# A change to a kernel

A Trainium2 kernel in Tile for eight cores. Each change is traced through the code before it is run; then its result is given, and at the end why.

## The inputs

From the reference program:

~~~python
kernel_name = 'mk_recurrent_d1_jaxref_r8_c731ec'
~~~

The reference program's inputs, by name, type and shape, before any split over the cores:

~~~text
L0_attn_inputs: bfloat16 [32, 256, 128]
L0_attn_Wq: bfloat16 [128, 64]
L0_attn_Wk: bfloat16 [128, 64]
L0_attn_Wg1: bfloat16 [128, 16]
L0_attn_Wg2: bfloat16 [16, 64]
L0_attn_Wv: bfloat16 [128, 128]
L0_attn_Wg: bfloat16 [128, 128]
L0_attn_bg: bfloat16 [128]
L0_attn_Wo: bfloat16 [128, 128]
L0_ffn_router_w: bfloat16 [8, 128]
L0_ffn_w1: bfloat16 [8, 128, 256]
L0_ffn_w2: bfloat16 [8, 256, 128]
~~~

## The kernel

This version passes the check below. Lines that stand in the diff are not repeated here, as marked.

~~~python
import numpy as np
import ml_dtypes
from concourse import mybir, bass
from concourse.libnrt import PhysicalAddress
from concourse.replica_groups import logical_to_physical_core_id, get_dma_mask_from_physical
BF = mybir.dt.bfloat16
F32 = mybir.dt.float32
U32 = mybir.dt.uint32
A = mybir.AluOpType
AF = mybir.ActivationFunctionType
X = mybir.AxisListType.X
NE = 8
LN_EPS = 1e-5
GN_EPS = 1e-5
def input_shard_spec():
    return {"L0_attn_inputs": (("core_a", "core_b", "hbm"), None, None)}
def _constants():
    ident = np.eye(128, dtype=np.float32)
    rep = np.zeros((4, 4, 4, 4, 4, 4, 8), np.float32)
    for k in range(4):
        for h in range(4):
            for c in range(4):
                rep[k, h, c, c, k, h, :] = 1.0
    rep = np.tile(rep.reshape(64, 512), (2, 1))
# ... lines 25 to 287 stand in the diff
~~~

## The check

Each version is built for the chip and then run in the instruction-level simulator with its race detector on. The run must end, and the outputs must be finite and agree with the reference within bounds. A version can fail by a data race, a semaphore race, a deadlock, NaN or inf, wrong values, a read of memory that it has not written, or a refusal by the build. The simulator fills memory that was never written with NaN and refuses most reads of bytes that still belong to an earlier tile. Tile gives a tile its slot at its first write; tiles of one tag take their slots in the order in which the code first writes them, while other ready work may be reordered; a deadlock over slots is found when the kernel is built.

## Change 1, to the kernel above

~~~diff
--- before.py
+++ after.py
@@ -25,263 +25,418 @@
     sel = np.zeros((4, 4, 8, 4, 8), np.float32)
     for h in range(4):
         sel[:, h, :, h, :] = np.eye(8, dtype=np.float32) - 0.125
-    full = np.concatenate([ident, rep, sel.reshape(128, 32)], axis=1)
-    return full.astype(ml_dtypes.bfloat16)
+    ctr = np.eye(128, dtype=np.float32) - 1.0 / 128
+    full = np.concatenate([rep, sel.reshape(128, 32), ctr], axis=1)
+    return ident.astype(ml_dtypes.bfloat16), full.astype(ml_dtypes.bfloat16)
+ORDER = """
+ms1:POOL ms0:POOL xTt0:PE st0:DVE xTt1:PE xTc0:ACT coll:POOL xTc1:ACT st1:DVE pv0:POOL rw1:PE pv2:POOL ln0:ACT
+pv3:POOL pk2:POOL wg1:PE pk0:POOL nb0:DVE wg2:DVE pv:POOL ln1:ACT rw2:DVE xna0:DVE wg3:PE rw3:PE xnb0:ACT
+rw4:DVE pq:POOL nb1:DVE xna1:DVE lg:PE pk3:POOL xnb1:ACT pk1:POOL wg4:DVE xnTt0:PE pv1:POOL r1:DVE r2:DVE
+xnTt1:PE xnTc0:ACT r3:DVE q0m:PE xnTc1:DVE r4:ACT kvm1:PE q0c:ACT r5:DVE dq0s:DMA kg0:PE vc1:ACT qk1m:PE
+ab0:DVE r6:PE kv01:DVE qk1c:ACT kvm2:PE e10:ACT r7:DVE dwd:DMA kg1:PE l10:ACT vc2:ACT v1m:PE gl0:DVE dq0:DMA
+kvm0:PE ab1:ACT v1c:DVE gh0:ACT Z0:PE kv02:DVE d1s:DMA e11:ACT vc0:ACT go0:DVE dwb0:DMA kvm3:PE l11:ACT
+kv00:DVE gm00:PE vc3:ACT gl1:DVE gm03:PE kv03:DVE gh1:ACT sc00:DVE H00:PE tab1:ACT H06:PE dq1:DMA sc03:DVE
+gm02:PE qs00:POOL dv1:DMA G00:ACT dk1:DMA gm01:PE go1:DVE qs03:POOL G06:ACT sc02:DVE H02:PE th0:ACT H05:PE
+sc01:DVE G02:ACT W06:POOL dwb1:DMA gm12:PE gm13:PE gz0:DVE G05:ACT qs01:DVE H01:PE qs02:DVE W02:DVE H03:PE
+G01:ACT gm11:PE W00:DVE G03:ACT W01:POOL W05:DVE H07:PE Y00:PE G07:ACT W03:DVE H10:PE kv11:DVE H04:PE kv12:DVE
+G10:ACT kv10:POOL sc11:DVE Y01:PE G04:ACT H13:PE sc12:DVE Y02:PE qs11:POOL G13:ACT O0:PE kv13:DVE W04:POOL
+Y03:PE sq0:ACT W10:DVE gm10:PE sc13:DVE H16:PE H12:PE sc10:DVE G16:ACT n00:POOL Y04:PE G12:ACT H11:PE qs13:DVE
+qs10:DVE qs12:POOL Y05:PE n10:DVE W16:DVE G11:ACT H14:PE n20:DVE W07:DVE W12:POOL Y06:PE G14:ACT n30:DVE O1:PE
+W11:DVE Y07:PE n40:DVE sq1:ACT W14:DVE H15:PE th20:ACT n50:DVE W13:POOL n01:DVE H17:PE G15:ACT n60:DVE g20:DVE
+Z1:PE G17:ACT n11:DVE n70:DVE Y10:PE n21:DVE n80:DVE n31:DVE gr0:DVE W15:POOL th1:ACT Y11:PE n41:DVE og0:DVE
+tab2:ACT Y12:PE gz1:DVE ot0:PE Y13:PE n51:DVE W17:POOL oc0:ACT n61:DVE n71:DVE Y14:PE n81:DVE gr1:DVE sp0:PE
+Y15:PE sg0:DVE Y16:PE og1:DVE fin0:DVE ot1:PE Y17:PE send0:POOL oc1:ACT si1b:ACT sp1:PE si1a:ACT sg1b:DVE
+sg1a:DVE fin1b:DVE fin1a:DVE send1a:POOL send1:POOL
+""".split()
 def kernel(tc, ins, outs):
     nc = tc.nc
     out = outs[0] if isinstance(outs, (list, tuple)) else outs
     w = {k.replace("L0_attn_", "").replace("L0_ffn_", "f_"): v for k, v in ins.items()}
-    cdram = nc.inline_tensor(_constants(), name="consts")
+    c_id, c_rest = _constants()
+    idram = nc.inline_tensor(c_id, name="ident")
+    cdram = nc.inline_tensor(c_rest, name="consts")
+    PE, V, S_, G, D = nc.tensor, nc.vector, nc.scalar, nc.gpsimd, nc.sync
+    ENG = {"DVE": V, "POOL": G}
     with (
         tc.sbuf_pool(name="sb", bufs=1) as sb,
         tc.sbuf_pool(name="wk", bufs=2) as wk,
         tc.psum_pool(name="ps", bufs=1) as ps,
         tc.tile_pool(name="dr", bufs=1, space=bass.MemoryType.DRAM) as dr,
+        tc.manual_schedule(),
     ):
-        recv = [sb.tile([128, 8, 512], BF, name=f"recv{i}") for i in range(2)]
-        def bank(dt=F32, shape=(128, 512)):
-            return ps.tile(list(shape), dt, name="m", tag="m", bufs=3)
-        nc.scalar.preload_act_table_set("natural_log_exp_and_others")
+        P = {}
+        def bank(key, dt=F32, shape=(128, 512), tag="m", bufs=3):
+            P[key] = ps.tile(list(shape), dt, name=tag, tag=tag, bufs=bufs)
+            return P[key]
+        def T(name, shape, dt=BF):
+            return sb.tile(list(shape), dt, name=name)
+        tord = lambda ap: ap.rearrange("q (p j) -> q j p", j=4)
+        nat = lambda ap: ap.rearrange("q (j p) -> q j p", j=4)
+        h8 = lambda t: t.rearrange("p j (h v) -> p (j h) v", v=8)
+        b8 = lambda ap: ap.unsqueeze(2).to_broadcast([128, 8, 8])
+        flat = lambda t: t.rearrange("p c t -> p (c t)")
+        flat4 = lambda t: t.rearrange("d a b c -> d (a b c)")
+        rows = lambda a: a.rearrange("(r c) t -> r (c t)", c=4)
+        recv = [T(f"recv{i}", (128, 8, 512)) for i in range(2)]
+        fin = [T(f"fin{i}", (128, 4, 128)) for i in range(2)]
+        xt = T("xt", (128, 2, 4, 128))
+        ident = T("ident", (128, 128))
+        cst = T("cst", (128, 672))
+        rep = cst[:, 0:512].rearrange("p (c q) -> p c q", c=4)
+        sel = cst[:, 512:544]
+        ctr = cst[:, 544:672]
+        wkk = T("wkk", (128, 64))
+        wv = T("wv", (128, 128))
+        wq = T("wq", (128, 64))
+        wg1 = T("wg1", (128, 16))
+        wg2 = T("wg2", (16, 64))
+        rw = T("rw", (8, 128))
+        w1s = T("w1s", (128, NE, 256))
+        w2s = T("w2s", (128, NE, 2, 128))
+        wg = T("wg", (128, 128))
+        bg = T("bg", (1, 128))
+        wo = T("wo", (128, 128))
+        ones = T("ones", (1, 128))
+        wkr = T("wkr", (128, 4, 4, 4, 8))
+        wvr = T("wvr", (128, 4, 4, 4, 8))
+        wqkp = T("wqkp", (128, 2, 64))
+        wvp = T("wvp", (128, 128))
+        st = T("st", (128, 8, 6), F32)
+        mv = T("mv", (128, 8, 2), F32)
+        rstd = T("rstd", (128, 8), F32)
+        nb = T("nb", (128, 8), F32)
+        lnv = T("lnv", (128, 8), F32)
+        xn = T("xn", (128, 2, 4, 128))
+        xT = T("xT", (128, 2, 512))
+        xnT = T("xnT", (128, 2, 512))
+        rwT = T("rwT", (128, 8))
+        rT = T("rT", (128, 2, 8))
+        wg1T = T("wg1T", (16, 128))
+        w12 = T("w12", (128, 64))
+        ab = [T(f"ab{u}", (128, 256), F32) for u in range(2)]
+        gl = [T(f"gl{u}", (128, 256), F32) for u in range(2)]
+        gf = [T(f"gf{u}", (128, 256), F32) for u in range(2)]
+        ghi = [T(f"ghi{u}", (128, 256)) for u in range(2)]
+        glo = [T(f"glo{u}", (128, 256)) for u in range(2)]
+        ls = T("ls", (128, 8, 8), F32)
+        mx = T("mx", (128, 8, 8), F32)
+        le = T("le", (128, 8, 8), F32)
+        dd = T("dd", (128, 8), F32)
+        wr = T("wr", (128, 2, 8, 4))
+        wT = T("wT", (64, 128))
+        wb = T("wb", (128, 2, 8, 512))
+        vr0 = T("vr0", (128, 4, 512))
+        vr1 = T("vr1", (128, 4, 512))
+        kr = [T(f"kr{u}", (128, 4, 512)) for u in range(2)]
+        qr = [T(f"qr{u}", (128, 4, 512)) for u in range(2)]
+        qkv = T("qkv", (128, 3, 512))
+        S = [T(f"S{u}", (128, 4, 512)) for u in range(2)]
+        hb = {}
+        sq = [T(f"sq{u}", (128, 4, 128), F32) for u in range(2)]
+        sqa = T("sqa", (128, 64, 4), F32)
+        sqb = T("sqb", (128, 64, 2), F32)
+        th = [T(f"th{u}", (128, 4, 128)) for u in range(2)]
+        gz = [T(f"gz{u}", (128, 4, 128)) for u in range(2)]
+        gr = [T(f"gr{u}", (128, 4, 128)) for u in range(2)]
+        og = [T(f"og{u}", (128, 4, 128)) for u in range(2)]
+        ogT = [T(f"ogT{u}", (128, 4, 128)) for u in range(2)]
+        nv = [T(f"nv{u}", (128, 64), F32) for u in range(2)]
+        nr = [T(f"nr{u}", (128, 64), F32) for u in range(2)]
+        na = [T(f"na{u}", (128, 64), F32) for u in range(2)]
+        npp = [T(f"np{u}", (128, 64), F32) for u in range(2)]
+        th2 = T("th2", (128, 4, 128), F32)
+        g2 = [T(f"g2{u}", (128, 4, 128), F32) for u in range(2)]
+        sg = [T(f"sg{u}", (128, 4, 128)) for u in range(2)]
+        d0 = dr.tile([64, 512], BF, name="d0")
+        d1 = dr.tile([2, 128, 512], BF, name="d1")
+        wd = dr.tile([64, 128], BF, name="wd")
         xs = w["inputs"].rearrange("(u s) l d -> u (s l) d", u=2)
-        xt = sb.tile([128, 2, 4, 128], BF, name="xt")
-        cst = sb.tile([128, 672], BF, name="cst")
         for u in range(2):
-            nc.sync.dma_start(out=xt[:, u], in_=xs[u].rearrange("(p j) d -> p j d", j=4))
-        nc.scalar.dma_start(out=cst[:], in_=cdram[:, :])
-        ident = cst[:, 0:128]
-        rep = cst[:, 128:640].rearrange("p (c q) -> p c q", c=4)
-        sel = cst[:, 640:672]
-        rw = sb.tile([8, 128], BF, name="rw")
-        nc.scalar.dma_start(out=rw[:], in_=w["f_router_w"][:, :])
-        wqk = sb.tile([128, 128], BF, name="wqk")
-        nc.sync.dma_start(out=wqk[:, 0:64], in_=w["Wq"][:, :])
-        nc.sync.dma_start(out=wqk[:, 64:128], in_=w["Wk"][:, :])
-        wg1 = sb.tile([128, 16], BF, name="wg1")
-        nc.scalar.dma_start(out=wg1[:], in_=w["Wg1"][:, :])
-        wg2 = sb.tile([16, 64], BF, name="wg2")
-        nc.scalar.dma_start(out=wg2[:], in_=w["Wg2"][:, :])
-        wv = sb.tile([128, 128], BF, name="wv")
-        nc.sync.dma_start(out=wv[:], in_=w["Wv"][:, :])
-        w1s = sb.tile([128, NE, 256], BF, name="w1s")
-        w2s = sb.tile([128, NE, 2, 128], BF, name="w2s")
-        nc.sync.dma_start(out=w1s[:], in_=w["f_w1"].rearrange("e d f -> d e f"))
-        nc.scalar.dma_start(out=w2s[:], in_=w["f_w2"].rearrange("e (p i) d -> p e i d", i=2))
-        wg = sb.tile([128, 128], BF, name="wg")
-        nc.gpsimd.dma_start(out=wg[:], in_=w["Wg"][:, :])
-        bg = sb.tile([1, 128], BF, name="bg")
-        nc.gpsimd.dma_start(out=bg[:], in_=w["bg"][:].unsqueeze(0))
-        wo = sb.tile([128, 128], BF, name="wo")
-        nc.gpsimd.dma_start(out=wo[:], in_=w["Wo"][:, :])
-        wqkp = sb.tile([128, 2, 64], BF, name="wqkp")
-        wg2p = sb.tile([16, 64], BF, name="wg2p")
-        wvp = sb.tile([128, 128], BF, name="wvp")
-        for i in range(2):
-            nc.gpsimd.tensor_copy(wqkp[:, i].rearrange("d (k s) -> d k s", k=4), wqk[:, i * 64:i * 64 + 64].rearrange("d (s k) -> d k s", k=4))
-        nc.gpsimd.tensor_copy(wg2p[:].rearrange("d (k s) -> d k s", k=4), wg2[:].rearrange("d (s k) -> d k s", k=4))
-        for h in range(4):
-            nc.gpsimd.tensor_copy(wvp[:, h * 32:h * 32 + 32].rearrange("d (v c) -> d v c", c=4), wv[:, h * 32:h * 32 + 32].rearrange("d (c v) -> d v c", c=4))
-        ones = sb.tile([1, 128], BF, name="ones")
-        nc.vector.memset(ones[:], 1.0)
+            D.dma_start(out=xt[:, u], in_=xs[u].rearrange("(p j) d -> p j d", j=4))
+        S_.dma_start(out=ident[:], in_=idram[:, :])
+        S_.dma_start(out=cst[:], in_=cdram[:, :])
+        S_.preload_act_table_set("natural_log_exp_and_others")
+        G.dma_start(out=wkk[:], in_=w["Wk"][:, :])
+        G.dma_start(out=wv[:], in_=w["Wv"][:, :])
+        D.dma_start(out=rw[:], in_=w["f_router_w"][:, :])
+        D.dma_start(out=wg1[:], in_=w["Wg1"][:, :])
+        D.dma_start(out=wg2[:], in_=w["Wg2"][:, :])
+        D.dma_start(out=wq[:], in_=w["Wq"][:, :])
+        D.dma_start(out=w1s[:], in_=w["f_w1"].rearrange("e d f -> d e f"))
+        D.dma_start(out=wg[:], in_=w["Wg"][:, :])
+        D.dma_start(out=bg[:], in_=w["bg"][:].unsqueeze(0))
+        D.dma_start(out=wo[:], in_=w["Wo"][:, :])
+        D.dma_start(out=w2s[:], in_=w["f_w2"].rearrange("e (p i) d -> p e i d", i=2))
+        V.memset(ones[:], 1.0)
+        X_ = {}
+        def step(*names):
+            def deco(f):
+                for n in names:
+                    X_[n] = f
+                return f
+            return deco
+        def transposes(key, src):
+            tp = bank(key, BF, (128, 4, 128))
+            for j in range(4):
+                PE.transpose(tp[:, j], src[:, j], ident[:])
+        def evac(e, dst, src, scale=1.0):
+            if e == "ACT":
+                S_.activation(dst, src, AF.Copy, scale=scale)
+            elif scale == 1.0:
+                V.tensor_copy(dst, src)
+            else:
+                V.tensor_scalar(dst, src, scale, None, A.mult)
+        k4 = wkk[:].rearrange("d (h c k) -> d c k h", h=4, c=4)
+        v4 = wv[:].rearrange("d (h c v) -> d c h v", h=4, c=4)
+        for c in range(4):
+            X_[f"pk{c}"] = lambda e, c=c: G.tensor_copy(wkr[:, c], k4[:, c].unsqueeze(3).to_broadcast([128, 4, 4, 8]))
+            X_[f"pv{c}"] = lambda e, c=c: G.tensor_copy(wvr[:, c], v4[:, c].unsqueeze(1).to_broadcast([128, 4, 4, 8]))
+        @step("pq")
+        def _(e):
+            for i, t in enumerate((wq, wkk)):
+                G.tensor_copy(wqkp[:, i].rearrange("d (k s) -> d k s", k=4), t[:].rearrange("d (s k) -> d k s", k=4))
+        @step("pv")
+        def _(e):
+            for h in range(4):
+                G.tensor_copy(wvp[:, h * 32:h * 32 + 32].rearrange("d (v c) -> d v c", c=4), wv[:, h * 32:h * 32 + 32].rearrange("d (c v) -> d v c", c=4))
         for u in range(2):
-            nc.gpsimd.memset(recv[u][:].bitcast(U32), 0)
-        with tc.collective(replica_groups=[list(range(8))], shared_outs=[r[:] for r in recv], sems=2) as cc:
-            rsum = sb.tile([8, 1], F32, name="rsum")
-            nc.vector.reduce_sum(rsum[:], rw[:], axis=X)
-            nc.vector.tensor_scalar(rsum[:], rsum[:], 1.0 / 128, None, A.mult)
-            rwc = sb.tile([8, 128], F32, name="rwc")
-            nc.vector.tensor_scalar(rwc[:], rw[:], rsum[:], None, A.subtract)
-            rhl = sb.tile([8, 2, 128], BF, name="rhl")
-            nc.vector.tensor_copy(rhl[:, 0], rwc[:])
-            nc.vector.tensor_tensor(rhl[:, 1], rwc[:], rhl[:, 0], A.subtract)
-            rT = sb.tile([128, 2, 8], BF, name="rT")
-            tp = bank(BF, (128, 2, 8))
-            for i in range(2):
-                nc.tensor.transpose(tp[:, i], rhl[:, i], ident[0:8, 0:8])
-            nc.vector.tensor_copy(rT[:], tp[:])
-            st = sb.tile([128, 8, 6], F32, name="st")
-            mv = sb.tile([128, 8, 2], F32, name="mv")
-            rstd = sb.tile([128, 8], F32, name="rstd")
-            lnv = sb.tile([128, 8], F32, name="lnv")
-            xn = sb.tile([128, 2, 4, 128], BF, name="xn")
-            xT = sb.tile([128, 2, 512], BF, name="xT")
-            xnT = sb.tile([128, 2, 512], BF, name="xnT")
-            lg = bank(F32, (128, 8, 8))
+            X_[f"xTt{u}"] = lambda e, u=u: transposes(f"xT{u}", xt[:, u])
+            X_[f"xTc{u}"] = lambda e, u=u: evac(e, xT[:, u].rearrange("p (j t) -> p j t", j=4), P[f"xT{u}"][:])
+            X_[f"xnTt{u}"] = lambda e, u=u: transposes(f"xnT{u}", xn[:, u])
+            X_[f"xnTc{u}"] = lambda e, u=u: evac(e, xnT[:, u].rearrange("p (j t) -> p j t", j=4), P[f"xnT{u}"][:])
+            def f_st(e, u=u):
+                for j in range(4):
+                    V.bn_stats(st[:, u * 4 + j], xt[:, u, j])
+                for j in range(4):
+                    V.bn_aggr(mv[:, u * 4 + j], st[:, u * 4 + j])
+            X_[f"st{u}"] = f_st
+            def f_ln(e, u=u):
+                s4 = slice(u * 4, u * 4 + 4)
+                S_.activation(lnv[:, s4], mv[:, s4, 1], AF.Ln, bias=LN_EPS)
+                S_.activation(rstd[:, s4], lnv[:, s4], AF.Exp, scale=-0.5)
+            X_[f"ln{u}"] = f_ln
+            def f_nb(e, u=u):
+                s2 = slice(u * 4 + 2, u * 4 + 4)
+                V.scalar_tensor_tensor(nb[:, s2], mv[:, s2, 0], -1.0, rstd[:, s2], A.mult, A.mult)
+            X_[f"nb{u}"] = f_nb
+            def f_xna(e, u=u):
+                for j in (0, 1):
+                    k = u * 4 + j
+                    V.tensor_scalar(xn[:, u, j], xt[:, u, j], mv[:, k, 0:1], rstd[:, k:k + 1], A.subtract, A.mult)
+            X_[f"xna{u}"] = f_xna
+            def f_xnb(e, u=u):
+                for j in (2, 3):
+                    k = u * 4 + j
+                    if e == "ACT":
+                        S_.activation(xn[:, u, j], xt[:, u, j], AF.Identity, bias=nb[:, k:k + 1], scale=rstd[:, k:k + 1])
+                    else:
+                        ENG[e].tensor_scalar(xn[:, u, j], xt[:, u, j], rstd[:, k:k + 1], nb[:, k:k + 1], A.mult, A.add)
+            X_[f"xnb{u}"] = f_xnb
+            def f_kg(e, u=u):
+                kg = bank(f"kg{u}", F32, (128, 256))
+                xsq = xnT[:, u].rearrange("d (j s p) -> d s j p", j=4, s=2)
+                for s in range(2):
+                    PE.matmul(kg[s * 64:(s + 1) * 64], w12[:], xsq[:, s], start=True, stop=True)
+            X_[f"kg{u}"] = f_kg
+            def f_ab(e, u=u):
+                if e == "ACT":
+                    S_.activation(ab[u][:], P[f"kg{u}"][:], AF.Abs)
+                else:
+                    V.tensor_scalar(ab[u][:].bitcast(U32), P[f"kg{u}"][:].bitcast(U32), 0x7FFFFFFF, None, A.bitwise_and)
+            X_[f"ab{u}"] = f_ab
+            X_[f"e1{u}"] = lambda e, u=u: S_.activation(ab[u][:], ab[u][:], AF.Exp, scale=-1.0)
+            X_[f"l1{u}"] = lambda e, u=u: S_.activation(ab[u][:], ab[u][:], AF.Ln, bias=1.0)
+            def f_gl(e, u=u):
+                V.scalar_tensor_tensor(tord(gl[u][:]), nat(P[f"kg{u}"][:]), 0.0, nat(ab[u][:]), A.min, A.subtract)
+                V.memset(gl[u][:, 0:1], -1e6)
+            X_[f"gl{u}"] = f_gl
+            def f_gh(e, u=u):
+                S_.activation(ghi[u][:], gl[u][:], AF.Exp, scale=1.0 / 16)
+                S_.activation(gf[u][:], gl[u][:], AF.Exp, scale=1.0 / 16)
+            X_[f"gh{u}"] = f_gh
+            X_[f"go{u}"] = lambda e, u=u: V.tensor_tensor(glo[u][:], gf[u][:], ghi[u][:], A.subtract)
+        X_["rw1"] = lambda e: PE.transpose(bank("rw1", BF, (128, 8))[:], rw[:], ident[0:8, 0:8])
+        X_["rw2"] = lambda e: V.tensor_copy(rwT[:], P["rw1"][:])
+        X_["rw3"] = lambda e: PE.matmul(bank("rw3", F32, (128, 8))[:], ctr, rwT[:], start=True, stop=True)
+        @step("rw4")
+        def _(e):
+            V.tensor_copy(rT[:, 0], P["rw3"][:])
+            V.tensor_tensor(rT[:, 1], P["rw3"][:], rT[:, 0], A.subtract)
+        X_["wg1"] = lambda e: PE.transpose(bank("wg1", BF, (16, 128))[:], wg1[:], ident[:])
+        X_["wg2"] = lambda e: V.tensor_copy(wg1T[:], P["wg1"][:])
+        X_["wg3"] = lambda e: PE.matmul(bank("wg3", F32, (128, 64))[:], wg1T[:], wg2[:], start=True, stop=True)
+        X_["wg4"] = lambda e: V.tensor_copy(w12[:].rearrange("d (k s) -> d k s", k=4), P["wg3"][:].rearrange("d (s k) -> d k s", k=4))
+        @step("lg")
+        def _(e):
+            lg = bank("lg", F32, (128, 8, 8), "y", 1)
             for u in range(2):
                 for j in range(4):
-                    nc.vector.bn_stats(st[:, u * 4 + j], xt[:, u, j])
-                    nc.vector.bn_aggr(mv[:, u * 4 + j], st[:, u * 4 + j])
-                sl = slice(u * 4, u * 4 + 4)
-                nc.scalar.activation(lnv[:, sl], mv[:, sl, 1], AF.Ln, bias=LN_EPS)
-                nc.scalar.activation(rstd[:, sl], lnv[:, sl], AF.Exp, scale=-0.5)
-                for j in range(4):
-                    k = u * 4 + j
-                    nc.vector.tensor_scalar(xn[:, u, j], xt[:, u, j], mv[:, k, 0:1], rstd[:, k:k + 1], A.subtract, A.mult)
-                tp = bank(BF, (128, 4, 128))
-                for j in range(4):
-                    nc.tensor.transpose(tp[:, j], xt[:, u, j], ident)
-                nc.scalar.copy(xT[:, u], tp[:].rearrange("p j t -> p (j t)"))
-                tp = bank(BF, (128, 4, 128))
-                for j in range(4):
-                    nc.tensor.transpose(tp[:, j], xn[:, u, j], ident)
-                nc.scalar.copy(xnT[:, u], tp[:].rearrange("p j t -> p (j t)"))
-            for u in range(2):
-                for j in range(4):
                     for i in range(2):
-                        nc.tensor.matmul(lg[:, u * 4 + j], xT[:, u, j * 128:(j + 1) * 128], rT[:, i], start=(u == 0 and j == 0 and i == 0), stop=(i == 1), skip_group_check=True)
-            kg = bank()
-            g1 = sb.tile([16, 2, 512], BF, name="g1")
-            for u in range(2):
-                p1 = bank()
-                nc.tensor.matmul(p1[0:16], wg1[:], xnT[:, u], start=True, stop=True)
-                nc.scalar.copy(g1[:, u], p1[0:16])
-            for u in range(2):
-                nc.tensor.matmul(kg[u * 64:(u + 1) * 64], wg2p[:], g1[:, u], start=True, stop=True)
-            ab = sb.tile([128, 512], F32, name="ab")
-            gf = sb.tile([128, 512], F32, name="gf")
-            nc.scalar.activation(ab[:], kg[:], AF.Abs)
-            nc.scalar.activation(ab[:], ab[:], AF.Exp, scale=-1.0)
-            nc.scalar.activation(ab[:], ab[:], AF.Ln, bias=1.0)
-            nc.vector.scalar_tensor_tensor(gf[:], kg[:], 0.0, ab[:], A.min, A.subtract)
-            nc.scalar.activation(gf[:], gf[:], AF.Exp, scale=1.0 / 16)
-            ghi = sb.tile([128, 512], BF, name="ghi")
-            glo = sb.tile([128, 512], BF, name="glo")
-            tord = lambda ap: ap.rearrange("q (p j) -> q j p", j=4)
-            nat = lambda ap: ap.rearrange("q (j p) -> q j p", j=4)
-            nc.gpsimd.tensor_copy(tord(ghi[:]), nat(gf[:]))
-            nc.gpsimd.tensor_tensor(tord(glo[:]), nat(gf[:]), tord(ghi[:]), A.subtract)
-            for t in (ghi, glo):
-                nc.gpsimd.memset(t[:, 0:512:256], 0.0)
-            rq = []
-            for u in range(2):
-                qkv = sb.tile([128, 2, 512], BF, name=f"qkv{u}")
-                for i in range(2):
-                    p = bank()
-                    nc.tensor.matmul(p[:], wqkp[:].rearrange("d i f -> d (i f)") if i == 0 else wvp[:], xnT[:, u], start=True, stop=True)
-                    nc.scalar.activation(tord(qkv[:, i]), nat(p[:]), AF.Copy, scale=1.0 if i == 0 else 0.5)
-                d = dr.tile([2, 128, 512], BF, name=f"qkvd{u}")
-                nc.sync.dma_start(out=d[:].rearrange("i p t -> p i t"), in_=qkv[:])
-                qr = sb.tile([128, 4, 512], BF, name=f"qr{u}")
-                kr = sb.tile([128, 4, 512], BF, name=f"kr{u}")
-                vr = sb.tile([128, 4, 512], BF, name=f"vr{u}")
-                flat = lambda t: t[:].rearrange("p c t -> p (c t)")
-                nc.sync.dma_start(out=flat(kr), in_=d[0, 64:128].rearrange("(r c) t -> r (c t)", c=4).unsqueeze(1).to_broadcast([16, 8, 2048]))
-                nc.sync.dma_start(out=flat(vr), in_=d[1].rearrange("(r c) t -> r (c t)", c=4).unsqueeze(0).to_broadcast([4, 32, 2048]))
-                nc.sync.dma_start(out=flat(qr), in_=d[0, 0:64].rearrange("(r c) t -> r (c t)", c=4).unsqueeze(1).to_broadcast([16, 8, 2048]))
-                rq.append((qr, kr, vr))
-            ls = sb.tile([128, 8, 8], F32, name="ls")
-            b8 = lambda ap: ap.unsqueeze(2).to_broadcast([128, 8, 8])
-            nc.vector.tensor_tensor(ls[:], lg[:], b8(rstd[:]), A.mult)
-            mx = sb.tile([128, 8, 8], F32, name="mx")
+                        PE.matmul(lg[:, u * 4 + j], xT[:, u, j * 128:(j + 1) * 128], rT[:, i], start=(u == 0 and j == 0 and i == 0), stop=(i == 1), skip_group_check=True)
+        X_["r1"] = lambda e: V.tensor_tensor(ls[:], P["lg"][:], b8(rstd[:]), A.mult)
+        @step("r2")
+        def _(e):
             for k in range(8):
-                nc.vector.max(mx[:, k], ls[:, k])
-            dd = sb.tile([128, 8], F32, name="dd")
-            nc.vector.tensor_tensor(dd[:], mx[:, :, 1], mx[:, :, 0], A.subtract)
-            nc.scalar.activation(dd[:], dd[:], AF.Exp)
-            nc.vector.tensor_scalar(dd[:], dd[:], 1.0, None, A.add)
-            nc.vector.reciprocal(dd[:], dd[:])
-            le = sb.tile([128, 8, 8], F32, name="le")
-            nc.vector.tensor_tensor(le[:], ls[:], b8(mx[:, :, 0]), A.subtract)
-            nc.scalar.activation(le[:], le[:], AF.Exp)
-            nc.scalar.preload_act_table_set("gelu_and_others")
-            nc.vector.tensor_tensor(ls[:], ls[:], b8(mx[:, :, 1]), A.is_ge)
-            nc.vector.tensor_tensor(ls[:], ls[:], b8(dd[:]), A.mult)
-            wr = sb.tile([128, 2, 8, 4], BF, name="wr")
-            nc.vector.tensor_tensor(wr[:].rearrange("p u e j -> p u j e"), le[:].rearrange("p (u j) e -> p u j e", u=2),
-                                    ls[:].rearrange("p (u j) e -> p u j e", u=2), A.mult)
-            tp = bank(BF, (64, 128))
-            nc.tensor.transpose(tp[:], wr[:].rearrange("p u e j -> p (u e j)"), ident)
-            wT = sb.tile([64, 128], BF, name="wT")
-            nc.vector.tensor_copy(wT[:], tp[:])
-            wd = dr.tile([64, 128], BF, name="wd")
-            nc.scalar.dma_start(out=wd[:], in_=wT[:])
-            wb = sb.tile([128, 2, 8, 512], BF, name="wb")
-            for u in range(2):
-                nc.scalar.dma_start(out=wb[:, u].rearrange("p e t -> p (e t)"),
-                                    in_=wd[u * 32:(u + 1) * 32].rearrange("r p -> (r p)").partition_broadcast(128))
-            for u in range(2):
-                qr, kr, vr = rq[u]
-                nc.vector.tensor_tensor(kr[:], kr[:], vr[:], A.mult)
-                S = sb.tile([128, 4, 512], BF, name=f"S{u}")
-                for c in range(4):
-                    gp = bank()
-                    nc.tensor.matmul(gp[:], rep[u * 64:u * 64 + 64, c], ghi[u * 64:u * 64 + 64, :], start=True, stop=False)
-                    nc.tensor.matmul(gp[:], rep[u * 64:u * 64 + 64, c], glo[u * 64:u * 64 + 64, :], start=False, stop=True)
-                    nc.vector.tensor_tensor_scan(S[:, c], gp[:], kr[:, c], 0.0, A.mult, A.add)
-                    nc.vector.tensor_tensor(S[:, c], S[:, c], qr[:, c], A.mult)
-                yp = ps.tile([128, 4, 128], F32, name="yp", tag="y", bufs=1)
-                for e in range(NE):
-                    hp = ps.tile([128, 2, 512], F32, name="hp", tag="h", bufs=2)
+                V.max(mx[:, k], ls[:, k])
+        @step("r3")
+        def _(e):
+            V.tensor_tensor(dd[:], mx[:, :, 1], mx[:, :, 0], A.subtract)
+            V.tensor_tensor(le[:], ls[:], b8(mx[:, :, 0]), A.subtract)
+        @step("r4")
+        def _(e):
+            S_.activation(dd[:], dd[:], AF.Exp)
+            S_.activation(le[:], le[:], AF.Exp)
+        @step("r5")
+        def _(e):
+            V.tensor_scalar(dd[:], dd[:], 1.0, None, A.add)
+            V.tensor_tensor(ls[:], ls[:], b8(mx[:, :, 1]), A.is_ge)
+            V.reciprocal(dd[:], dd[:])
+            V.tensor_tensor(ls[:], ls[:], le[:], A.mult)
+            V.tensor_tensor(wr[:].rearrange("p u e j -> p u j e"), ls[:].rearrange("p (u j) e -> p u j e", u=2),
+                            b8(dd[:]).rearrange("p (u j) e -> p u j e", u=2), A.mult)
+        X_["r6"] = lambda e: PE.transpose(bank("r6", BF, (64, 128))[:], wr[:].rearrange("p u e j -> p (u e j)"), ident[:])
+        X_["r7"] = lambda e: V.tensor_copy(wT[:], P["r6"][:])
+        X_["dwd"] = lambda e: D.dma_start(out=wd[:], in_=wT[:])
+        for u in range(2):
+            X_[f"dwb{u}"] = lambda e, u=u: D.dma_start(out=wb[:, u].rearrange("p e t -> p (e t)"),
+                                                      in_=wd[u * 32:(u + 1) * 32].rearrange("r p -> (r p)").partition_broadcast(128))
+        for c in range(4):
+            def f_kvm(e, c=c):
+                p = bank(f"kv{c}", F32, (128, 2, 512), "h", 2)
+                PE.matmul(p[:, 1], flat4(wvr[:, c]), xnT[:, 0], start=True, stop=True)
+                PE.matmul(p[:, 0], flat4(wkr[:, c]), xnT[:, 0], start=True, stop=True)
+            X_[f"kvm{c}"] = f_kvm
+            X_[f"vc{c}"] = lambda e, c=c: S_.activation(vr0[:, c], P[f"kv{c}"][:, 1], AF.Copy, scale=0.5)
+            X_[f"kv0{c}"] = lambda e, c=c: V.tensor_tensor(tord(kr[0][:, c]), nat(P[f"kv{c}"][:, 0]), nat(vr0[:, c]), A.mult)
+            X_[f"kv1{c}"] = lambda e, c=c: ENG[e].tensor_tensor(kr[1][:, c], kr[1][:, c], vr1[:, c], A.mult)
+        X_["q0m"] = lambda e: PE.matmul(bank("q0", F32, (64, 512))[:], wqkp[:, 0], xnT[:, 0], start=True, stop=True)
+        X_["q0c"] = lambda e: evac(e, tord(qkv[0:64, 0]), nat(P["q0"][:]))
+        X_["dq0s"] = lambda e: D.dma_start(out=d0[:], in_=qkv[0:64, 0])
+        X_["dq0"] = lambda e: D.dma_start(out=flat(qr[0]), in_=rows(d0[:]).unsqueeze(1).to_broadcast([16, 8, 2048]))
+        X_["qk1m"] = lambda e: PE.matmul(bank("qk1")[:], wqkp[:].rearrange("d i f -> d (i f)"), xnT[:, 1], start=True, stop=True)
+        X_["qk1c"] = lambda e: evac(e, tord(qkv[:, 1]), nat(P["qk1"][:]))
+        X_["v1m"] = lambda e: PE.matmul(bank("v1")[:], wvp[:], xnT[:, 1], start=True, stop=True)
+        X_["v1c"] = lambda e: evac(e, tord(qkv[:, 2]), nat(P["v1"][:]), 0.5)
+        X_["d1s"] = lambda e: D.dma_start(out=d1[:].rearrange("i p t -> p i t"), in_=qkv[:, 1:3])
+        X_["dk1"] = lambda e: D.dma_start(out=flat(kr[1]), in_=rows(d1[0, 64:128]).unsqueeze(1).to_broadcast([16, 8, 2048]))
+        X_["dv1"] = lambda e: D.dma_start(out=flat(vr1), in_=rows(d1[1]).unsqueeze(0).to_broadcast([4, 32, 2048]))
+        X_["dq1"] = lambda e: D.dma_start(out=flat(qr[1]), in_=rows(d1[0, 0:64]).unsqueeze(1).to_broadcast([16, 8, 2048]))
+        X_["tab1"] = lambda e: S_.preload_act_table_set("gelu_and_others")
+        X_["tab2"] = lambda e: S_.preload_act_table_set("silu_and_others")
+        for u in range(2):
+            for c in range(4):
+                def f_gm(e, u=u, c=c):
+                    gp = bank(f"g{u}{c}")
+                    for s in range(2):
+                        r = slice(s * 64, (s + 1) * 64)
+                        for i, t in enumerate((ghi, glo)):
+                            PE.matmul(gp[:, s * 256:(s + 1) * 256], rep[r, c], t[u][r], start=(s == 0 and i == 0), stop=(i == 1), skip_group_check=True)
+                X_[f"gm{u}{c}"] = f_gm
+                X_[f"sc{u}{c}"] = lambda e, u=u, c=c: V.tensor_tensor_scan(S[u][:, c], P[f"g{u}{c}"][:], kr[u][:, c], 0.0, A.mult, A.add)
+                X_[f"qs{u}{c}"] = lambda e, u=u, c=c: ENG[e].tensor_tensor(S[u][:, c], S[u][:, c], qr[u][:, c], A.mult)
+            for x in range(NE):
+                def f_H(e, u=u, x=x):
+                    hp = bank(f"h{u}{x}", F32, (128, 2, 512), "h", 2)
                     for i in range(2):
-                        nc.tensor.matmul(hp[:, i], w1s[:, e, i::2], xnT[:, u], start=True, stop=True)
-                    hb = wk.tile([128, 2, 512], BF, name="hb", bufs=8)
-                    nc.scalar.activation(hb[:], hp[:], AF.Gelu)
-                    nc.vector.tensor_tensor(hb[:], hb[:], wb[:, u, e].unsqueeze(1).to_broadcast([128, 2, 512]), A.mult)
+                        PE.matmul(hp[:, i], w1s[:, x, i::2], xnT[:, u], start=True, stop=True)
+                X_[f"H{u}{x}"] = f_H
+                def f_G(e, u=u, x=x):
+                    hb[u, x] = T(f"hb{u}{x}", (128, 2, 512))
+                    S_.activation(hb[u, x][:], P[f"h{u}{x}"][:], AF.Gelu)
+                X_[f"G{u}{x}"] = f_G
+                X_[f"W{u}{x}"] = lambda e, u=u, x=x: ENG[e].tensor_tensor(
+                    hb[u, x][:], hb[u, x][:], wb[:, u, x].unsqueeze(1).to_broadcast([128, 2, 512]), A.mult)
+                def f_Y(e, u=u, x=x):
+                    if x == 0:
+                        bank(f"y{u}", F32, (128, 4, 128), "y", 1)
                     for i in range(2):
                         for j in range(4):
-                            nc.tensor.matmul(yp[:, j], hb[:, i, j * 128:(j + 1) * 128], w2s[:, e, i], start=(e == 0 and i == 0 and j == 0), stop=(e == NE - 1 and i == 1), skip_group_check=True)
-                op = bank(F32, (128, 4, 128))
+                            PE.matmul(P[f"y{u}"][:, j], hb[u, x][:, i, j * 128:(j + 1) * 128], w2s[:, x, i], start=(x == 0 and i == 0 and j == 0), stop=(x == NE - 1 and i == 1), skip_group_check=True)
+                X_[f"Y{u}{x}"] = f_Y
+            def f_O(e, u=u):
+                op = bank(f"o{u}", F32, (128, 4, 128))
                 for j in range(4):
                     for c in range(4):
-                        nc.tensor.matmul(op[:, j].rearrange("p (h c v) -> p c h v", h=4, c=4)[:, c], S[:, c, j::4], sel, start=(j == 0 and c == 0), stop=True, skip_group_check=True)
-                zp = bank(F32, (128, 4, 128))
-                for j in range(4):
-                    nc.tensor.matmul(zp[:, j], xnT[:, u, j * 128:(j + 1) * 128], wg[:], start=(j == 0), stop=False, skip_group_check=True)
-                    nc.tensor.matmul(zp[:, j], ones[:], bg[:], start=False, stop=True, skip_group_check=True)
-                th = wk.tile([128, 4, 128], BF, name="th")
-                nc.scalar.activation(th[:], zp[:], AF.Tanh, scale=0.5)
-                gz = wk.tile([128, 4, 128], BF, name="gz")
-                nc.vector.scalar_tensor_tensor(gz[:], th[:], 1.0, zp[:], A.add, A.mult)
-                sq = wk.tile([128, 4, 128], F32, name="sq")
-                nc.scalar.activation(sq[:], op[:], AF.Square)
-                v = wk.tile([128, 64], F32, name="v")
-                nc.vector.tensor_reduce(v[:], sq[:].rearrange("p j (h v) -> p (j h) v", v=8), X, A.add)
-                nc.vector.tensor_scalar(v[:], v[:], 8 * GN_EPS, None, A.add)
-                r = wk.tile([128, 64], F32, name="r")
-                nc.vector.tensor_scalar(r[:].bitcast(U32), v[:].bitcast(U32), 1, 0xFFFFFFFF, A.logical_shift_right, A.bitwise_xor)
-                nc.vector.tensor_scalar_add_int(r[:].bitcast(U32), r[:].bitcast(U32), 0x5F3759DF + 1)
-                nc.vector.tensor_scalar(v[:], v[:], -0.5, None, A.mult)
-                a = wk.tile([128, 64], F32, name="a")
-                for it in range(3):
-                    f = 1.0 if it < 2 else 8 ** 0.5 / 4
-                    nc.vector.tensor_tensor(a[:], r[:], r[:], A.mult)
-                    nc.vector.scalar_tensor_tensor(a[:], a[:], f, v[:], A.mult, A.mult)
-                    nc.vector.scalar_tensor_tensor(r[:], a[:], 1.5 * f, r[:], A.add, A.mult)
-                gr = wk.tile([128, 4, 128], BF, name="gr")
-                nc.gpsimd.tensor_tensor(gr[:].rearrange("p j (h v) -> p (j h) v", v=8), gz[:].rearrange("p j (h v) -> p (j h) v", v=8),
-                                        r[:].unsqueeze(2).to_broadcast([128, 64, 8]), A.mult)
-                og = wk.tile([128, 4, 128], BF, name="og")
-                nc.vector.tensor_tensor(og[:], op[:], gr[:], A.mult)
-                tp = bank(BF, (128, 4, 128))
-                for j in range(4):
-                    nc.tensor.transpose(tp[:, j], og[:, j], ident)
-                ogT = wk.tile([128, 4, 128], BF, name="ogT")
-                nc.scalar.copy(ogT[:], tp[:])
-                sp = bank(F32, (128, 4, 128))
-                for j in range(4):
-                    nc.tensor.matmul(sp[:, j], ogT[:, j], wo[:], start=(j == 0), stop=True, skip_group_check=True)
-                th2 = wk.tile([128, 4, 128], F32, name="th2")
-                nc.scalar.activation(th2[:], yp[:], AF.Tanh, scale=0.5)
-                g2 = wk.tile([128, 4, 128], F32, name="g2")
-                nc.vector.scalar_tensor_tensor(g2[:], th2[:], 1.0, yp[:], A.add, A.mult)
-                sg = wk.tile([128, 4, 128], BF, name="sg")
-                nc.vector.tensor_tensor(sg[:], sp[:], g2[:], A.mult)
-                fin = sb.tile([128, 512], BF, name=f"fin{u}")
-                nc.vector.tensor_tensor(fin[:], sg[:].rearrange("p j d -> p (j d)"), xt[:, u].rearrange("p j d -> p (j d)"), A.add)
-                for arm in tc.SwitchCoreId([mybir.EngineType.Pool]):
-                    rank = arm.logical % 8
-                    root = arm.logical - rank
-                    dphys = logical_to_physical_core_id(root, arm.node_id_4)
-                    if rank == 0:
-                        cc.wait_entry_barrier(synchronizes=[recv[u][:]])
-                        tot = 0
-                        for s in range(1, 8):
-                            sphys = logical_to_physical_core_id(root + s, arm.node_id_4)
-                            tot += bin(get_dma_mask_from_physical(sphys, dphys)).count("1")
-                        cc.wait_inc(cc.sems[u], tot, acquire=[recv[u][:]])
-                    else:
-                        pa = PhysicalAddress.from_phys(dphys, node_id=arm.node_id_4)
-                        cc.remote_dma(recv[u][:, rank, :], fin[:], remote_sem=cc.sems[u], pid=pa.pnc, routing_id=pa.rid,
-                                      dma_engine_mask=get_dma_mask_from_physical(int(arm) % 128, dphys))
-                o = out.rearrange("(r u s) l d -> u r (s l d)", r=8, u=2)[u]
-                nc.sync.dma_start(out=o[0].rearrange("(p f) -> p f", p=128), in_=fin[:])
-                nc.sync.dma_start(out=o[1:8].rearrange("r (p f) -> p r f", p=128), in_=recv[u][:, 1:8])
+                        PE.matmul(op[:, j].rearrange("p (h c v) -> p c h v", h=4, c=4)[:, c], S[u][:, c, j::4], sel, start=(j == 0 and c == 0), stop=True, skip_group_check=True)
+            X_[f"O{u}"] = f_O
+            X_[f"sq{u}"] = lambda e, u=u: S_.activation(sq[u][:], P[f"o{u}"][:], AF.Square)
+            def f_Z(e, u=u):
+                zp = bank(f"z{u}", F32, (128, 4, 128))
+                PE.matmul(zp[:], ones[:], bg[:].unsqueeze(1).to_broadcast([1, 4, 128]), start=True, stop=False, skip_group_check=True)
+                for j in range(4):
+                    PE.matmul(zp[:, j], xnT[:, u, j * 128:(j + 1) * 128], wg[:], start=False, stop=True, skip_group_check=True)
+            X_[f"Z{u}"] = f_Z
+            X_[f"th{u}"] = lambda e, u=u: S_.activation(th[u][:], P[f"z{u}"][:], AF.Tanh, scale=0.5)
+            X_[f"gz{u}"] = lambda e, u=u: V.scalar_tensor_tensor(gz[u][:], th[u][:], 1.0, P[f"z{u}"][:], A.add, A.mult)
+            def f_n0(e, u=u):
+                s = h8(sq[u])
+                if e == "DVE":
+                    V.tensor_reduce(nv[u][:], s, X, A.add)
+                else:
+                    G.tensor_tensor(sqa[:], s[:, :, 0:4], s[:, :, 4:8], A.add)
+                    G.tensor_tensor(sqb[:], sqa[:, :, 0:2], sqa[:, :, 2:4], A.add)
+                    G.tensor_tensor(nv[u][:], sqb[:, :, 0], sqb[:, :, 1], A.add)
+            X_[f"n0{u}"] = f_n0
+            f = 8 ** 0.5 / (4, 2)[u]
+            U = lambda t: t[:].bitcast(U32)
+            X_[f"n1{u}"] = lambda e, u=u: V.tensor_scalar(nv[u][:], nv[u][:], 8 * GN_EPS, None, A.add)
+            X_[f"n2{u}"] = lambda e, u=u: V.tensor_scalar(U(nr[u]), U(nv[u]), 1, 0xFFFFFFFF, A.logical_shift_right, A.bitwise_xor)
+            X_[f"n3{u}"] = lambda e, u=u: V.tensor_scalar_add_int(U(nr[u]), U(nr[u]), 0x5F3759DF + 1)
+            X_[f"n4{u}"] = lambda e, u=u: V.tensor_tensor(na[u][:], nr[u][:], nr[u][:], A.mult)
+            X_[f"n5{u}"] = lambda e, u=u: V.tensor_tensor(na[u][:], na[u][:], nv[u][:], A.mult)
+            X_[f"n6{u}"] = lambda e, u=u, f=f: V.tensor_scalar(npp[u][:], na[u][:], 0.375 * f, -1.25 * f, A.mult, A.add)
+            X_[f"n7{u}"] = lambda e, u=u: V.tensor_tensor(npp[u][:], npp[u][:], na[u][:], A.mult)
+            X_[f"n8{u}"] = lambda e, u=u, f=f: V.scalar_tensor_tensor(nr[u][:], npp[u][:], 1.875 * f, nr[u][:], A.add, A.mult)
+            X_[f"gr{u}"] = lambda e, u=u: ENG[e].tensor_tensor(h8(gr[u]), h8(gz[u]), nr[u][:].unsqueeze(2).to_broadcast([128, 64, 8]), A.mult)
+            X_[f"og{u}"] = lambda e, u=u: V.tensor_tensor(og[u][:], P[f"o{u}"][:], gr[u][:], A.mult)
+            X_[f"ot{u}"] = lambda e, u=u: transposes(f"ot{u}", og[u])
+            X_[f"oc{u}"] = lambda e, u=u: evac(e, ogT[u][:], P[f"ot{u}"][:])
+            def f_sp(e, u=u):
+                sp = bank(f"sp{u}", F32, (128, 4, 128))
+                for j in range(4):
+                    PE.matmul(sp[:, j], ogT[u][:, j], wo[:], start=(j == 0), stop=True, skip_group_check=True)
+            X_[f"sp{u}"] = f_sp
+        X_["th20"] = lambda e: S_.activation(th2[:], P["y0"][:], AF.Tanh, scale=0.5)
+        X_["g20"] = lambda e: V.scalar_tensor_tensor(g2[0][:], th2[:], 1.0, P["y0"][:], A.add, A.mult)
+        X_["sg0"] = lambda e: V.tensor_tensor(sg[0][:], P["sp0"][:], g2[0][:], A.mult)
+        X_["fin0"] = lambda e: ENG[e].tensor_tensor(fin[0][:], sg[0][:], xt[:, 0], A.add)
+        for i, x in enumerate("ab"):
+            js = slice(2 * i, 2 * i + 2)
+            X_[f"si1{x}"] = lambda e, js=js: S_.activation(g2[1][:, js], P["y1"][:, js], AF.Silu)
+            X_[f"sg1{x}"] = lambda e, js=js: V.tensor_tensor(sg[1][:, js], P["sp1"][:, js], g2[1][:, js], A.mult)
+            X_[f"fin1{x}"] = lambda e, js=js: V.tensor_tensor(fin[1][:, js], sg[1][:, js], xt[:, 1, js], A.add)
+        X_["ms0"] = lambda e: G.memset(recv[0][:].bitcast(U32), 0)
+        X_["ms1"] = lambda e: G.memset(recv[1][:].bitcast(U32), 0)
+        orr = out.rearrange("(r u s) l d -> u r (s l d)", r=8, u=2)
+        cc = None
+        def send(n, u, js):
+            src = fin[u][:, js].rearrange("p j d -> p (j d)")
+            cols = slice(js.start * 128, js.stop * 128)
+            for arm in tc.SwitchCoreId([mybir.EngineType.Pool]):
+                rank = arm.logical % 8
+                root = arm.logical - rank
+                dphys = logical_to_physical_core_id(root, arm.node_id_4)
+                if rank == 0:
+                    if n == 0:
+                        cc.wait_entry_barrier(synchronizes=[r[:] for r in recv])
+                    tot = 0
+                    for s in range(1, 8):
+                        sphys = logical_to_physical_core_id(root + s, arm.node_id_4)
+                        tot += bin(get_dma_mask_from_physical(sphys, dphys)).count("1")
+                    cc.wait_inc(cc.sems[n], tot, acquire=[recv[u][:, :, cols]])
+                else:
+                    pa = PhysicalAddress.from_phys(dphys, node_id=arm.node_id_4)
+                    cc.remote_dma(recv[u][:, rank, cols], src, remote_sem=cc.sems[n], pid=pa.pnc, routing_id=pa.rid,
+                                  dma_engine_mask=get_dma_mask_from_physical(int(arm) % 128, dphys))
+            D.dma_start(out=orr[u][0].rearrange("(p f) -> p f", p=128)[:, cols], in_=src)
+            D.dma_start(out=orr[u][1:8].rearrange("r (p f) -> p r f", p=128)[:, :, cols], in_=recv[u][:, 1:8, cols])
+        X_["send0"] = lambda e: send(0, 0, slice(0, 4))
+        X_["send1a"] = lambda e: send(1, 1, slice(0, 2))
+        X_["send1"] = lambda e: send(2, 1, slice(2, 4))
+        names = [s.split(":") for s in ORDER]
+        cut = [n for n, _ in names].index("coll")
+        for n, e in names[:cut]:
+            X_[n](e)
+        with tc.collective(replica_groups=[list(range(8))], shared_outs=[r[:] for r in recv], sems=3) as cc:
+            for n, e in names[cut + 1:]:
+                X_[n](e)
~~~

### Trace

1. Hunks in order.
 - `_constants` returns two tensors: `ident`, and 672 columns of `rep`, `sel` and the new `ctr`.
 - `ORDER` plus `tc.manual_schedule()` fix the order of named steps.
 - SBUF becomes single-buffer tiles; hb becomes sixteen tiles.
 - PSUM stays at `m` 3 banks, `h` 2x2 and `y` 1, 8 in all; `lg` moves to `y`.
 - Router centring runs on PE through `ctr`, and Wg1·Wg2 is folded into `w12`.
 - Gates are re-laid as [128,256] per u, with s on partitions.
 - K and V for u=0 come from PE replication (`wkr`, `wvr`); u=1 still goes through DRAM `d1`.
 - rsqrt becomes one cubic step; u=1 uses Silu.
 - Sends become three, with `sems=3`.

2. Constants. `rep` is 512 columns, `sel` 32 and `ctr` 128, so 672 matches `cst`. 127/128 and -1/128 are exact in bf16. `rw3` gives ctr.T @ rwT, the centred router weight, and `rw4` splits it into a high and a low part. The values agree with the removed subtraction.

3. Tag `m`: can an allocation come before a release it needs? Trip by trip: xT0 and xT1 are freed by `xTc0`/`xTc1` before `rw1`. kg0, qk1 and r6 make three; `qk1c` and `r7` precede `kg1`. Then kg0, kg1 and v1 make three; `gl0` and `v1c` precede `Z0`. At `gm00`: kg1, z0, g00; `gl1` stands before `gm03`. At `gm01`: z0, g02, g01, since sc00 and sc03 are past. `gm12`, `gm13` join z0; `gz0` precedes `gm11`. `O0` follows sc11 and sc12, and `gm10` makes g13, o0, g10. At `Z1`: o0, o1, z1; `og0` and `gz1` precede `ot0`. Never more than three are live. Slots come from a free pool, so kg0 outliving qk1 does not block.

4. Tag `h`, two slots: kv1 is freed by `kv01` before `kvm2`; kv2 and kv0 are live until `kv02`, before `kvm3`; `kv00` and `kv03` precede `H00`. Middle: H01 and H03 follow G02 and G05; H10 and H04 follow G03 and G07. Last: H15 and H17 follow G11 and G14. Tag `y`: `r1` reads lg before `Y00`; `g20` precedes `Y10`. A slot cycle is not formed.

5. Does each read follow its producer? `pk1`/`pv1` precede `kvm1`, `pq` precedes `q0m`, `pv` precedes `v1m`, and `wg4` precedes `kg0`. `dwd` precedes `dwb0`, which precedes `W06`; `dwb1` precedes `W02` and every u=1 weight step. `qk1c` and `v1c` precede `d1s`, then `dq1`, `dv1`, `dk1`, then `kv11`. qs00..qs03 precede `O0`, and qs10..qs13 precede `O1`. W10..W17 each precede the same-numbered Y. No unwritten bytes turn up.

6. Gate layout. `"d (j s p) -> d s j p"` gives 4x64 columns per s, and `kg[s * 64:(s + 1) * 64]` writes separate quadrants, so each `start=True` clears only its own. `tord`/`nat` with 256 columns order time as 4p+j, one sequence of 256 per s. `V.memset(gl[u][:, 0:1], -1e6)` yields exp(-62500)=0 at the first column of both sequences, replacing the removed zero memset. It follows the write it overlaps on DVE, and Tile records that dependency.

7. PSUM sharing in `f_gm`. For s=0 lhsT is on partitions 0-63, for s=1 on 64-127; both write `gp[:, s * 256:(s + 1) * 256]`, all 128 partitions of one bank. Bits: the single start at s=0,i=0 clears the bank; s=1,i=0 finds clear bits and overwrites; i=1 adds. The sums are right.

8. Is there a collision in that bank? The old code used one 64-row group per bank. The Trainium skill says TensorE writes from different row tiles into one bank and quadrant can collide, and that software must keep them apart. Tile gives two TensorE instructions queue order only, so nothing printed separates the s=0,i=1 and s=1,i=0 matmuls beyond the PE queue. The skill's in-order completion of matmuls does not stop overlap of streaming. This is a genuine hazard on the chip. Whether the race detector treats two writes of one in-order engine to disjoint columns as a conflict is not settled by the printed lines. The item stays open.

9. K/V for u=0: `wkr[:, c]` has column (k,h,v), and wkk is read as (h c k). The u=1 path stores (k,h,c) rows and repeats each 8 times, the same partition map. `wvr` is (k,h,v) against rows (h v) repeated 4 times, and 0.5 is kept in `vc` and `v1c`. `kv0` has one PSUM input.

10. Engine legality: the POOL compute steps (ms, pk, pv, pq, qs, W, kv10, n00) touch only SBUF. Transposes write the input's dtype. `ab0` masks 4-byte PSUM data as U32. Large tiles: hb 32 KiB, wb, recv 16 each, k/q/v 24, S 8; the total is near 160 KiB of about 208.

11. Numerics: y=r(1.875-1.25a+0.375a²) with a=vr² is a third-order step; a seed a few percent off ends near 1e-4. Factor: sqrt8/4 for u=0, where gz and g2 are both doubled; sqrt8/2 for u=1, where only gz is. `tab1` follows `gh1`; `tab2` follows G17 and `th1`. Values hold within bf16.

12. Sends: both memsets stand before the collective, and rank 0 takes the entry barrier once, over both recv tiles. Each send has its own `cc.sems[n]` and total, and acquires exactly the columns then read. Peers may write columns 256-511 of recv[1] while 0-255 are read, which is disjoint. fin1b and fin1a precede `send1a`. No POOL work follows the sends, so rank 0's wait blocks no producer.

13. Weighing: nothing certain was found. The riskiest access is the shared `gp` bank in `f_gm`. Its values are closed by `start=(s == 0 and i == 0)` and disjoint columns; its collision risk is left open and would show as a bank conflict. The forecast leans to a pass, with the bank conflict as the main alternative.

Verdict before the run: it passes the check (chance of passing: 66 in 100).

### Result

The version failed with a data race.

~~~text
concourse.bass_interp.WorkerRaceCondition: Worker process crashed during simulation: 1 (exit code 1), 2 (exit code 1), 3 (exit code 1), 4 (exit code 1), 5 (exit code 1), 6 (exit code 1), 7 (exit code 1), 8 (exit code 1)
Worker 1 raised bass_rust.PsumBankConflict: PSUM bank conflict (core 0): PE WRITE(m_394) and the earlier PE WRITE(m_394) both use PSUM bank 2, partitions 0-31, and nothing orders them: the earlier instruction is PE instruction #118 and engine PE is only synchronized with PE instructions through #96. PSUM collision: two Tensor Engine matmuls from different row tiles (stationary operands at SBUF partitions 0 and 64, tiling mode 64x128) write the same PSUM bank quadrant (partitions 0-127 and 0-127) without ordering. The PE array runs different row tiles of one tiling mode concurrently; on trn2 th [cut]
Prior Instruction I-396 :  PE Matmult wait:S[DVE_88]>=53 out=[dt.float32@m_394_set:[[512, 128], [1, 256]]] in=[dt.bfloat16@glo0_150_set:[[256, 64], [1, 256]], dt.bfloat16@cst_113_set:[[672, 64], [1, 128]]] start_tensor_calc=False stop_tensor_calc=True tile_size=(64, 128) tile_position=(0, 0) ldweights=False  layer=timed_kernel
Current Instruction I-397 :  PE Matmult out=[dt.float32@m_394_set+256:[[512, 128], [1, 256]]] in=[dt.bfloat16@ghi0_148_set+16384:[[256, 64], [1, 256]], dt.bfloat16@cst_113_set+43008:[[672, 64], [1, 128]]] start_tensor_calc=False stop_tensor_calc=False tile_size=(64, 128) tile_position=(64, 0) ldweights=False  layer=timed_kernel
Prior Instruction Traceback:
File "kernel.py", line 442, in kernel
X_[n](e)
File "kernel.py", line 333, in f_gm
PE.matmul(gp[:, s * 256:(s + 1) * 256], rep[r, c], t[u][r], start=(s == 0 and i == 0), stop=(i == 1), skip_group_check=True)
~~~

## Trying a fix

Step 8 found this: `glo0` on partitions 0-63 and `ghi0` on 64-127 write one bank of `m_394` from row tiles (0, 0) and (64, 0). A repair must use one row tile; a second bank per `gp` would strain tag `m`, so zero-padded `rep` halves serve.

~~~diff
--- before.py
+++ after.py
@@ -27,5 +27,6 @@
         sel[:, h, :, h, :] = np.eye(8, dtype=np.float32) - 0.125
     ctr = np.eye(128, dtype=np.float32) - 1.0 / 128
-    full = np.concatenate([rep, sel.reshape(128, 32), ctr], axis=1)
+    top = (np.arange(128) < 64).astype(np.float32)[:, None]
+    full = np.concatenate([rep * top, rep * (1.0 - top), sel.reshape(128, 32), ctr], axis=1)
     return ident.astype(ml_dtypes.bfloat16), full.astype(ml_dtypes.bfloat16)
 ORDER = """
@@ -82,8 +83,8 @@
         xt = T("xt", (128, 2, 4, 128))
         ident = T("ident", (128, 128))
-        cst = T("cst", (128, 672))
-        rep = cst[:, 0:512].rearrange("p (c q) -> p c q", c=4)
-        sel = cst[:, 512:544]
-        ctr = cst[:, 544:672]
+        cst = T("cst", (128, 1184))
+        rep = cst[:, 0:1024].rearrange("p (s c q) -> p s c q", s=2, c=4)
+        sel = cst[:, 1024:1056]
+        ctr = cst[:, 1056:1184]
         wkk = T("wkk", (128, 64))
         wv = T("wv", (128, 128))
@@ -329,7 +330,6 @@
                     gp = bank(f"g{u}{c}")
                     for s in range(2):
-                        r = slice(s * 64, (s + 1) * 64)
                         for i, t in enumerate((ghi, glo)):
-                            PE.matmul(gp[:, s * 256:(s + 1) * 256], rep[r, c], t[u][r], start=(s == 0 and i == 0), stop=(i == 1), skip_group_check=True)
+                            PE.matmul(gp[:, s * 256:(s + 1) * 256], rep[:, s, c], t[u][:], start=(s == 0 and i == 0), stop=(i == 1), skip_group_check=True)
                 X_[f"gm{u}{c}"] = f_gm
                 X_[f"sc{u}{c}"] = lambda e, u=u, c=c: V.tensor_tensor_scan(S[u][:, c], P[f"g{u}{c}"][:], kr[u][:, c], 0.0, A.mult, A.add)
~~~

All four matmuls of `f_gm` now contract 128 rows, so no two row tiles meet in the bank. The zero half adds only zeros, as every gate is finite and written. `cst` has 512+512+32+128 = 1184 columns, 1 KiB more per partition; slots and order stay. `f_kg` splits columns over full rows and is legal. `f_Z` mixes 1 and 128 rows as the passing kernel did. A later hidden fault, in the sends or the values, is the main risk. Chance of passing: 76 in 100.

The patched version passed the check.

The run confirms that the bank conflict is gone and that no later fault was hidden behind it; nothing was run on a chip. The patch cures the fault: every matmul of `f_gm` uses the full rows, so no second row tile is left to collide. The words "A repair must use one row tile" were too strict: a wait between the two row tiles' matmuls, or a bank for each, would also keep them apart. The patch gives up the two 64-row tiles, and with them any overlap between the halves, and takes 1 KiB more of `cst` per partition.

## Why change 1 failed

The rule that decides the case is that of the Trainium skill's PSUM page: two TensorE writes from different row tiles of one tiling mode must not be in flight together in one bank and quadrant, whichever columns they write; software has to order them or keep them apart. Before the change, `rep[u * 64:u * 64 + 64, c]` kept both matmuls of a bank in one row tile.

A chip would be harmed: that page reports error 1004 measured for such writes at 4 or more fp32 columns, and here there are 256.

The trace in hindsight. Step 8 reached exactly the failing pair, "the s=0,i=1 and s=1,i=0 matmuls", and then left it open: "Whether the race detector treats two writes of one in-order engine to disjoint columns as a conflict is not settled by the printed lines." The disjoint columns were allowed to count as a possible defence. The first run settles the detector's side: it raised a PSUM bank conflict, and the result counts that as a data race.

Step 7's "The sums are right" covers the accumulate bits, and would hold only without a collision. Step 13's "nothing certain was found" is therefore wrong: no line orders the pair beyond the queue. The slot counts in steps 3 and 4 agree with the build, which found no deadlock over slots, and the patched version leaves them as they were.

To carry over. When a change puts matmuls whose operands start at different SBUF partitions with fewer than 128 rows into one PSUM bank, compare their row tiles and output quadrants. Between different row tiles of one tiling mode, queue order and disjoint columns do not protect a shared quadrant; a wait between the two, a separate bank or one common row tile does.
